# A change to a kernel

A Trainium2 kernel in Tile for eight cores. Each change is traced through the code before it is run; then its result is given, and at the end why.

## The inputs

From the reference program:

~~~python
kernel_name = 'mk_adj_resnorm_d1_adj_r2_9131c3'
_drawn_inputs = setup_float32
def setup_float32(seed: int=0):
    np.random.seed(seed)
    _w = jnp.asarray
    def _rec_inputs():
        import jax
        import jax.numpy as jnp
        _gk = jax.random.key(0)
        x = -0.0005963 + 1.001 * jax.random.normal(jax.random.fold_in(_gk, 1), (2048, 256), jnp.float32)
        _a = jax.random.bernoulli(jax.random.fold_in(_gk, 2), 0.00390625, (2048, 2048))
        _af = _a.astype(jnp.float32)
        adj = _af
        return (x, adj)
    x, adj = _rec_inputs()
    def _L0_gnn_setup():
        import jax, jax.numpy as jnp
        import numpy as np
        N = 3072
        D_IN = 256
        D_OUT = 256
        DENSITY = 0.005
        key = jax.random.key(0)
        ks = jax.random.split(key, 12)
        x = jax.random.normal(ks[0], (N, D_IN), dtype=jnp.float32)
        adj_a = (jax.random.uniform(ks[1], (N, N)) < DENSITY).astype(jnp.float32)
        adj_b = (jax.random.uniform(ks[2], (N, N)) < DENSITY).astype(jnp.float32)
        W_sa = jax.random.normal(ks[3], (D_IN, D_OUT), dtype=jnp.float32) * (1.414 / np.sqrt(D_IN + D_OUT))
        a_sa = jax.random.normal(ks[4], (1, 2 * D_OUT), dtype=jnp.float32) * (1.414 / np.sqrt(1 + 2 * D_OUT))
        stdv = 1.0 / np.sqrt(D_OUT)
        W_gcnb = jax.random.uniform(ks[5], (D_IN, D_OUT), minval=-stdv, maxval=stdv, dtype=jnp.float32)
        b_gcnb = jax.random.uniform(ks[6], (D_OUT,), minval=-stdv, maxval=stdv, dtype=jnp.float32)
        s = 1.0 / np.sqrt(2 * D_IN)
        Wa = jax.random.uniform(ks[7], (1, 2 * D_IN), minval=-s, maxval=s, dtype=jnp.float32)
        ba = jax.random.uniform(ks[8], (1,), minval=-s, maxval=s, dtype=jnp.float32)
        Wb = jax.random.uniform(ks[9], (1, 2 * D_IN), minval=-s, maxval=s, dtype=jnp.float32)
        bb = jax.random.uniform(ks[10], (1,), minval=-s, maxval=s, dtype=jnp.float32)
        return {'x': x, 'adj_a': adj_a, 'adj_b': adj_b, 'W_sa': W_sa, 'a_sa': a_sa, 'W_gcnb': W_gcnb, 'b_gcnb': b_gcnb, 'Wa': Wa, 'ba': ba, 'Wb': Wb, 'bb': bb}
    _L0_gnn_all = _L0_gnn_setup()
    _L0_gnn_in = {k: v for k, v in _L0_gnn_all.items() if k in ('W_sa', 'a_sa', 'W_gcnb', 'b_gcnb', 'Wa', 'ba', 'Wb', 'bb')}
    del _L0_gnn_all
    return {'x': x, 'adj': adj, 'L0_gnn_W_sa': _L0_gnn_in['W_sa'], 'L0_gnn_a_sa': _L0_gnn_in['a_sa'], 'L0_gnn_W_gcnb': _L0_gnn_in['W_gcnb'], 'L0_gnn_b_gcnb': _L0_gnn_in['b_gcnb'], 'L0_gnn_Wa': _L0_gnn_in['Wa'], 'L0_gnn_ba': _L0_gnn_in['ba'], 'L0_gnn_Wb': _L0_gnn_in['Wb'], 'L0_gnn_bb': _L0_gnn_in['bb']}
def setup_float32(seed=0):
    import zlib
    import numpy as np
    out = dict(_drawn_inputs(seed))
    spreads = {}
    factors = {'L0_gnn_a_sa': 2.762, 'L0_gnn_b_gcnb': 8.0, 'L0_gnn_Wa': 2.769}
    for name, (base, spread) in spreads.items():
        noise = np.random.default_rng([zlib.crc32(name.encode()), seed]).standard_normal(out[name].shape)
        drawn = base * np.exp(spread * noise) if base else spread * noise
        out[name] = jnp.asarray(drawn.astype(out[name].dtype))
    for name, factor in factors.items():
        out[name] = (out[name] * factor).astype(out[name].dtype)
    return out
def setup_inputs():
    return {k: jnp.asarray(v).astype(jnp.bfloat16) for k, v in setup_float32(0).items()}
~~~

## The kernel

This version passes the check below.

~~~python
import concourse.bass as bass
import concourse.tile as tile
from concourse import mybir
from concourse.libnrt import PhysicalAddress, get_dma_mask_from_physical, logical_to_physical_core_id
from concourse.masks import make_identity
F32 = mybir.dt.float32
BF = mybir.dt.bfloat16
ALU = mybir.AluOpType
ACTF = mybir.ActivationFunctionType
ENG = mybir.EngineType
GROUPS = [list(range(8))]
GS = 258
HS = 258
def input_shard_spec():
    return {
        "adj": (("core_a", "core_b", "hbm"), None),
        "x": (("core_a", "core_b", "hbm"), None),
    }
def kernel(tc, ins, outs):
    nc = tc.nc
    x, adj = ins["x"], ins["adj"]
    W, a = ins["L0_gnn_W_sa"], ins["L0_gnn_a_sa"]
    Wg, bg = ins["L0_gnn_W_gcnb"], ins["L0_gnn_b_gcnb"]
    Wa, ba, Wb, bb = ins["L0_gnn_Wa"], ins["L0_gnn_ba"], ins["L0_gnn_Wb"], ins["L0_gnn_bb"]
    out = outs[0]
    with (
        tc.sbuf_pool(name="const", bufs=1) as cp,
        tc.sbuf_pool(name="work", bufs=2) as wp,
        tc.psum_pool(name="ps_tr", bufs=2) as ptr,
        tc.psum_pool(name="ps_acc", bufs=1) as pacc,
        tc.manual_schedule(engines={ENG.PE, ENG.SP, ENG.Activation, ENG.DVE, ENG.Pool}),
    ):
        xo = cp.tile([128, 2, 256], BF, name="xo")
        W_sb = cp.tile([128, 2, 256], BF, name="W_sb")
        Wg_sb = cp.tile([128, 2, 256], BF, name="Wg_sb")
        adj_sb = [[cp.tile([128, 1024], BF, name=f"adj{t}{g}") for g in range(2)] for t in range(2)]
        a_row = cp.tile([1, 512], BF, name="a_row")
        wrow = cp.tile([8, 128], BF, name="wrow")
        brow = cp.tile([1, 258], BF, name="brow")
        adj_v = adj.rearrange("(p t) (g j) -> t g p j", t=2, g=2)
        nc.gpsimd.dma_start(out=a_row[:], in_=a[:, :])
        nc.gpsimd.dma_start(out=wrow[0:4, :], in_=Wa.rearrange("o (h f) -> (o h) f", h=4))
        nc.sync.dma_start(out=xo[:], in_=x.rearrange("(p t) d -> p t d", t=2))
        nc.sync.dma_start(out=W_sb[:], in_=W.rearrange("(k p) o -> p k o", p=128))
        nc.sync.dma_start(out=Wg_sb[:], in_=Wg.rearrange("(k p) o -> p k o", p=128))
        for t in range(2):
            for g in range(2):
                nc.sync.dma_start(out=adj_sb[t][g][:], in_=adj_v[t, g])
        wu = cp.tile([128, 128], BF, name="wu")
        nc.vector.memset(wu[:], 0.0)
        mhalf = cp.tile([128, 1], F32, name="mhalf")
        nc.vector.memset(mhalf[:], -0.5)
        ones = cp.tile([1, 128], BF, name="ones")
        nc.vector.memset(ones[:], 1.0)
        ident = cp.tile([128, 128], BF, name="ident")
        make_identity(nc, ident[:])
        nc.gpsimd.dma_start(out=wrow[4:8, :], in_=Wb.rearrange("o (h f) -> (o h) f", h=4))
        warm = cp.tile([128, 1], F32, name="warm")
        nc.scalar.activation(out=warm[:], in_=mhalf[:], func=ACTF.Exp)
        my_g = [cp.tile([128, GS], BF, name=f"my_g{t}") for t in range(2)]
        my_h = [cp.tile([128, HS], BF, name=f"my_h{t}") for t in range(2)]
        my_s = cp.tile([128, 2], F32, name="my_s")
        all_s = cp.tile([128, 8, 2], F32, name="all_s")
        all_g = [cp.tile([128, 8, GS], BF, name=f"all_g{t}") for t in range(2)]
        all_h = [cp.tile([128, 8, HS], BF, name=f"all_h{t}") for t in range(2)]
        y_all = [cp.tile([128, 8, 256], BF, name=f"y_all{t}") for t in range(2)]
        for t in range(2):
            nc.vector.memset(my_h[t][:, 256:HS], 0.0)
        wu_ps = pacc.tile([128, 128], F32, name="U0")
        def busy(n):
            for _ in range(n):
                nc.tensor.matmul(wu_ps[:], lhsT=wu[:], rhs=wu[:], start=True, stop=True)
        busy(19)
        with tc.collective(
            replica_groups=GROUPS,
            shared_outs=[t[:] for t in (all_s, *all_g, *all_h, *y_all)],
            sems=8,
        ) as cc:
            def spread(sem, every, mine, pattern="R p d -> S p R d"):
                inc = cc.remote_dma_broadcast_einops(every, mine, remote_sem=cc.sems[sem], repeat=pattern)
                cc.wait_inc(cc.sems[sem], inc, acquire=[every])
            def to_rank0(pieces, before):
                for arm in tc.SwitchCoreId([ENG.Pool, ENG.SP, ENG.DVE]):
                    rank = arm.logical % 8
                    chip = arm.logical - rank
                    def phys(lg):
                        return logical_to_physical_core_id(lg, arm.node_id_4, trn_type="TRN2")
                    root = phys(chip)
                    for (t, ps, sem), ahead in zip(pieces, before):
                        if ahead:
                            ahead()
                        if rank:
                            pa = PhysicalAddress.from_phys(root, node_id=arm.node_id_4)
                            cc.remote_dma(
                                y_all[t][ps, rank, :], y_all[t][ps, 0, :], remote_sem=cc.sems[sem], pid=pa.pnc,
                                routing_id=pa.rid, dma_engine_mask=get_dma_mask_from_physical(arm.pa.phys, root))
                        else:
                            inc = sum(get_dma_mask_from_physical(phys(chip + r), root).bit_count() for r in range(1, 8))
                            cc.wait_inc(cc.sems[sem], inc, acquire=[y_all[t][ps]])
                            nc.sync.dma_start(out=out.rearrange("(r p t) d -> t p r d", r=8, t=2)[t][ps], in_=y_all[t][ps])
            xoT = [cp.tile([128, 2, 128], BF, name=f"xoT{k}") for k in range(2)]
            aB = [pacc.tile([128, 256], F32, name=n) for n in ("U1", "misc")]
            def spread_a(l):
                nc.tensor.matmul(aB[l][:], lhsT=ones[:], rhs=a_row[:, l * 256 : (l + 1) * 256], start=True, stop=True)
            for k in range(2):
                ps = ptr.tile([128, 2, 128], BF, name="aT_ps")
                for t in range(2):
                    nc.tensor.transpose(ps[:, t, :], xo[:, t, k * 128 : (k + 1) * 128], ident[:])
                nc.scalar.copy(out=xoT[k][:], in_=ps[:])
            spread_a(1)
            spread_a(0)
            wT = pacc.tile([128, 2, 2, 2], BF, name="tps")
            nc.tensor.transpose(wT[:].rearrange("p l h k -> p (l h k)"), wrow[:], ident[0:8, 0:8])
            busy(1)
            w32 = cp.tile([128, 2, 2], F32, name="w32")
            junk = [cp.tile([128, 256], F32, name=f"junk{k}") for k in range(2)]
            def fold_a(l, k):
                nc.vector.scalar_tensor_tensor(
                    out=junk[k][:], in0=W_sb[:, k, :], scalar=1.0, in1=aB[l][:],
                    op0=ALU.mult, op1=ALU.mult, accum_out=w32[:, k, l : l + 1],
                )
            for k in range(2):
                fold_a(1, k)
            cols = cp.tile([128, 2, 2, 3], BF, name="cols")
            nc.vector.tensor_copy(out=cols[:, 0, :, 2:3], in_=w32[:, :, 1:2])
            nc.vector.tensor_copy(out=cols[:, :, :, 0:2].rearrange("p h k l -> p l h k"), in_=wT[:])
            fold_a(0, 0)
            G = [pacc.tile([128, 260], F32, name=f"G{t}") for t in range(2)]
            U = [pacc.tile([128, 260], F32, name=f"U{t}") for t in range(2)]
            def own(ps, t, cols, first=True, ks=(0, 1)):
                for k in ks:
                    nc.tensor.matmul(ps, lhsT=xoT[k][:, t, :], rhs=cols[:, k, :],
                                     start=(first and k == 0), stop=(k == 1), skip_group_check=True)
            own(G[0][:, 0:256], 0, Wg_sb)
            nc.scalar.copy(out=my_g[0][:, 0:256], in_=G[0][:, 0:256])
            own(G[1][:, 0:256], 1, Wg_sb, ks=(0,))
            rows = ptr.tile([128, 2, 3], F32, name="aT_ps")
            for t in range(2):
                own(rows[:, t], t, cols[:, 0], first=(t == 0))
            nc.vector.tensor_scalar(out=my_s[:], in0=rows[:, :, 2], scalar1=-0.99, scalar2=None, op0=ALU.mult)
            spread(7, all_s[:], my_s[:])
            for t in range(2):
                nc.vector.tensor_copy(out=my_g[t][:, 256:258], in_=rows[:, t, 0:2])
            spread(0, all_g[0][:], my_g[0][:])
            own(G[1][:, 0:256], 1, Wg_sb, ks=(1,))
            nc.scalar.copy(out=my_g[1][:, 0:256], in_=G[1][:, 0:256])
            spread(1, all_g[1][:], my_g[1][:])
            own(U[0][:, 0:256], 0, W_sb)
            fold_a(0, 1)
            own(U[1][:, 0:256], 1, W_sb)
            q = cp.tile([128, 2, 1], F32, name="q")
            nc.scalar.activation(out=q[:, :, 0], in_=my_s[:], func=ACTF.Exp, scale=0.01 / 0.99)
            wlB = cp.tile([128, 2, 128], BF, name="wlB")
            nc.vector.tensor_copy(out=wlB[:], in_=w32[:, :, 0:1].to_broadcast([128, 2, 128]))
            for t in range(2):
                nc.vector.tensor_copy(out=my_h[t][:, 256:257], in_=q[:, t])
                nc.scalar.activation(out=my_h[t][:, 0:256], in_=U[t][:, 0:256], func=ACTF.Copy, scale=q[:, t])
                spread(2 + t, all_h[t][:], my_h[t][:])
            nc.gpsimd.dma_start(out=brow[:, 0:256], in_=bg.rearrange("(o f) -> o f", o=1))
            nc.gpsimd.dma_start(out=brow[:, 256:257], in_=ba.rearrange("(o f) -> o f", o=1))
            nc.gpsimd.dma_start(out=brow[:, 257:258], in_=bb.rearrange("(o f) -> o f", o=1))
            aT = [[cp.tile([128, 2, 4, 128], BF, name=f"aT{t}{g}") for g in range(2)] for t in range(2)]
            eT = [[cp.tile([128, 2, 4, 128], BF, name=f"eT{t}{g}") for g in range(2)] for t in range(2)]
            E1 = [cp.tile([128, 2, 4, 2, 128], BF, name=f"E{g}") for g in range(2)]
            def transposes(t, g):
                ps = (ptr if t == 0 else pacc).tile([128, 2, 4, 128], BF, name="aT_ps" if t == 0 else f"U{g}")
                for b in range(2):
                    for r in range(4):
                        nc.tensor.transpose(
                            ps[:, b, r, :],
                            adj_sb[t][g][:, r * 256 : (r + 1) * 256].rearrange("p (q b) -> p b q", b=2)[:, b, :],
                            ident[:])
                nc.vector.tensor_copy(out=aT[t][g][:], in_=ps[:])
            transposes(0, 0)
            slB = pacc.tile([128, 260], F32, name="misc")
            for k in range(2):
                nc.tensor.matmul(slB[:, 0:256], lhsT=wlB[:, k], rhs=xoT[k][:].rearrange("p t i -> p (t i)"),
                                 start=(k == 0), stop=(k == 1), skip_group_check=True)
            for t in range(2):
                own(slB[:, 256 + t : 257 + t], t, wlB[:, :, 0:1], False)
            transposes(0, 1)
            Gs = [pacc.tile([128, 260], F32, name=f"G{t}") for t in range(2)]
            transposes(1, 0)
            transposes(1, 1)
            for t in range(2):
                nc.tensor.matmul(Gs[t][:, 0:258], lhsT=ones[:], rhs=brow[:], start=True, stop=False, skip_group_check=True)
            for t in range(2):
                own(Gs[t][:, 256:258], t, cols[:, 1, :, 0:2], False)
            el = cp.tile([128, 2], F32, name="el")
            nc.scalar.activation(out=el[:], in_=slB[:, 256:258], func=ACTF.Exp, scale=0.01)
            eps = cp.tile([128, 2], F32, name="eps")
            nc.vector.tensor_scalar(out=eps[:], in0=el[:], scalar1=1e-5, scalar2=None, op0=ALU.mult)
            def bound(g, b, rs):
                for r4 in rs:
                    nc.scalar.activation(out=E1[g][:, b, r4].rearrange("p t i -> p (t i)"), in_=slB[:, 0:256],
                                         func=ACTF.Exp, scale=-0.99, bias=all_s[:, g * 4 + r4, b : b + 1])
            mk = [[cp.tile([128, 2, 4, 128], BF, name=f"mk{t}{g}") for g in range(2)] for t in range(2)]
            def mask(t, g):
                nc.vector.tensor_scalar(out=mk[t][g][:], in0=aT[t][g][:], scalar1=0.0, scalar2=None, op0=ALU.not_equal)
            def weights(t, g, b=slice(0, 2)):
                nc.vector.tensor_tensor(
                    out=eT[t][g][:, b].rearrange("p b r i -> p (b r) i"), in0=mk[t][g][:, b].rearrange("p b r i -> p (b r) i"),
                    in1=E1[g][:, b, :, t, :].rearrange("p b r i -> p (b r) i"), op=ALU.min)
            Us = [(pacc.tile([128, 129], F32, name=f"U{t}"), ptr.tile([128, 128], F32, name="aT_ps")) for t in range(2)]
            def agg(t, b, g):
                for r4 in range(4):
                    nc.tensor.matmul(Gs[t][:, 0:258], lhsT=aT[t][g][:, b, r4, :], rhs=all_g[b][:, g * 4 + r4, 0:258],
                                     start=False, stop=(b == 1 and g == 1 and r4 == 3), skip_group_check=True)
            def attend(t, g, part):
                ps, sl = Us[t][part], (slice(128, 257), slice(0, 128))[part]
                for b in range(2):
                    for r4 in range(4):
                        nc.tensor.matmul(ps[:], lhsT=eT[t][g][:, b, r4, :], rhs=all_h[b][:, g * 4 + r4, sl],
                                         start=(g == 0 and b == 0 and r4 == 0), stop=(g == 1 and b == 1 and r4 == 3))
            att = cp.tile([128, 2, 2], F32, name="att")
            iatt = cp.tile([128, 2, 2], F32, name="iatt")
            zg = [cp.tile([128, 256], F32, name=f"zg{t}") for t in range(2)]
            def gate():
                for t in range(2):
                    nc.scalar.activation(out=att[:, t], in_=Gs[t][:, 256:258], func=ACTF.Tanh, scale=0.5)
                nc.vector.tensor_scalar(out=att[:], in0=att[:], scalar1=0.5, scalar2=0.5, op0=ALU.mult, op1=ALU.add)
                nc.vector.tensor_scalar(out=iatt[:, 1], in0=att[:, :, 0], scalar1=1e-30, scalar2=None, op0=ALU.max)
                nc.vector.reciprocal(out=iatt[:, 0], in_=iatt[:, 1])
                nc.vector.tensor_tensor(out=iatt[:, 1], in0=iatt[:, 0], in1=eps[:], op=ALU.mult)
                for t in range(2):
                    nc.scalar.activation(out=zg[t][:], in_=Gs[t][:, 0:256], func=ACTF.Copy, scale=att[:, t, 1:2])
            hs = [slice(128, 256), slice(0, 128)]
            z = [cp.tile([128, 256], F32, name=f"z{t}") for t in range(2)]
            th = [cp.tile([128, 256], F32, name=f"th{t}") for t in range(2)]
            y = [cp.tile([128, 256], F32, name=f"y{t}") for t in range(2)]
            den = [cp.tile([128, 2], F32, name=f"den{t}") for t in range(2)]
            st = [cp.tile([128, 2, 6], F32, name=f"st{t}") for t in range(2)]
            mv = [cp.tile([128, 2], F32, name=f"mv{t}") for t in range(2)]
            ve = [cp.tile([128, 1], F32, name=f"ve{t}") for t in range(2)]
            rstd = [cp.tile([128, 1], F32, name=f"rstd{t}") for t in range(2)]
            def steps(t):
                def norm():
                    nc.vector.tensor_scalar(out=den[t][:, 0:1], in0=Us[t][0][:, 128:129], scalar1=iatt[:, 0, t : t + 1],
                                            scalar2=iatt[:, 1, t : t + 1], op0=ALU.mult, op1=ALU.add)
                def inv():
                    nc.vector.reciprocal(out=den[t][:, 1:2], in_=den[t][:, 0:1])
                def comb(h):
                    s = hs[h]
                    nc.vector.scalar_tensor_tensor(out=z[t][:, s], in0=Us[t][h][:, 0:128], scalar=den[t][:, 1:2],
                                                   in1=zg[t][:, s], op0=ALU.mult, op1=ALU.add)
                    nc.scalar.activation(out=th[t][:, s], in_=z[t][:, s], func=ACTF.Tanh, scale=0.5)
                def resid(s):
                    nc.vector.scalar_tensor_tensor(out=y[t][:, s], in0=th[t][:, s], scalar=0.5, in1=xo[:, t, s],
                                                   op0=ALU.mult, op1=ALU.add)
                def stats(h):
                    nc.vector.bn_stats(out=st[t][:, h, :], in_=y[t][:, hs[h]])
                def aggr():
                    nc.vector.bn_aggr(out=mv[t][:], in_=st[t][:])
                def root():
                    nc.vector.tensor_scalar(out=ve[t][:], in0=mv[t][:, 1:2], scalar1=1e-5, scalar2=None, op0=ALU.add)
                def power():
                    nc.gpsimd.tensor_tensor(out=rstd[t][:], in0=ve[t][:], in1=mhalf[:], op=ALU.pow)
                def emit():
                    nc.vector.tensor_scalar(out=y_all[t][:, 0, :], in0=y[t][:], scalar1=mv[t][:, 0:1],
                                            scalar2=rstd[t][:], op0=ALU.subtract, op1=ALU.mult)
                return {"norm": norm, "inv": inv, "z0": lambda: comb(0), "z1": lambda: comb(1),
                        "y0": lambda: resid(hs[0]), "y1": lambda: resid(hs[1]),
                        "s0": lambda: stats(0), "s1": lambda: stats(1), "aggr": aggr, "root": root, "power": power, "emit": emit}
            def finish():
                f = [steps(t) for t in range(2)]
                for step in ("0norm 0inv 0z0 0z1 1norm 0y0 1inv 0y1 1z0 0s0 0s1 0aggr 1z1 0root 0power 1y0 1y1 0emit 1s0 1s1 "
                             "1aggr 1root").split():
                    f[int(step[0])][step[1:]]()
                def last():
                    f[1]["power"]()
                    f[1]["emit"]()
                to_rank0([(0, slice(0, 128), 4), (1, slice(0, 64), 5), (1, slice(64, 128), 6)], [None, last, None])
            for g in range(2):
                for t in range(2):
                    mask(t, g)
            bound(0, 0, range(4))
            bound(0, 1, range(4))
            for b in range(2):
                for t in range(2):
                    for g in range(2):
                        agg(t, b, g)
            weights(0, 0)
            weights(1, 0)
            bound(1, 0, range(4))
            for t in range(2):
                weights(t, 1, slice(0, 1))
            bound(1, 1, range(4))
            for t in range(2):
                weights(t, 1, slice(1, 2))
            gate()
            for t in range(2):
                for g in range(2):
                    for part in range(2):
                        attend(t, g, part)
            finish()
~~~

## The check

Each version is built for the chip and then run in the instruction-level simulator with its race detector on. The run must end, and the outputs must be finite and agree with the reference within bounds. A version can fail by a data race, a semaphore race, a deadlock, NaN or inf, wrong values, a read of memory that it has not written, or a refusal by the build. The simulator fills memory that was never written with NaN and refuses most reads of bytes that still belong to an earlier tile. Tile gives a tile its slot at its first write; tiles of one tag take their slots in the order in which the code first writes them, while other ready work may be reordered; a deadlock over slots is found when the kernel is built.

## Change 1, to the kernel above

~~~diff
--- before.py
+++ after.py
@@ -46,6 +46,11 @@
         for t in range(2):
             for g in range(2):
                 nc.sync.dma_start(out=adj_sb[t][g][:], in_=adj_v[t, g])
+                if (t, g) == (0, 0):
+                    nc.sync.dma_start(out=wrow[4:8, :], in_=Wb.rearrange("o (h f) -> (o h) f", h=4))
+        nc.sync.dma_start(out=brow[:, 0:256], in_=bg.rearrange("(o f) -> o f", o=1))
+        nc.sync.dma_start(out=brow[:, 256:257], in_=ba.rearrange("(o f) -> o f", o=1))
+        nc.sync.dma_start(out=brow[:, 257:258], in_=bb.rearrange("(o f) -> o f", o=1))
         wu = cp.tile([128, 128], BF, name="wu")
         nc.vector.memset(wu[:], 0.0)
         mhalf = cp.tile([128, 1], F32, name="mhalf")
@@ -54,7 +59,6 @@
         nc.vector.memset(ones[:], 1.0)
         ident = cp.tile([128, 128], BF, name="ident")
         make_identity(nc, ident[:])
-        nc.gpsimd.dma_start(out=wrow[4:8, :], in_=Wb.rearrange("o (h f) -> (o h) f", h=4))
         warm = cp.tile([128, 1], F32, name="warm")
         nc.scalar.activation(out=warm[:], in_=mhalf[:], func=ACTF.Exp)
         my_g = [cp.tile([128, GS], BF, name=f"my_g{t}") for t in range(2)]
@@ -109,9 +113,6 @@
                 nc.scalar.copy(out=xoT[k][:], in_=ps[:])
             spread_a(1)
             spread_a(0)
-            wT = pacc.tile([128, 2, 2, 2], BF, name="tps")
-            nc.tensor.transpose(wT[:].rearrange("p l h k -> p (l h k)"), wrow[:], ident[0:8, 0:8])
-            busy(1)
             w32 = cp.tile([128, 2, 2], F32, name="w32")
             junk = [cp.tile([128, 256], F32, name=f"junk{k}") for k in range(2)]
             def fold_a(l, k):
@@ -119,21 +120,23 @@
                     out=junk[k][:], in0=W_sb[:, k, :], scalar=1.0, in1=aB[l][:],
                     op0=ALU.mult, op1=ALU.mult, accum_out=w32[:, k, l : l + 1],
                 )
-            for k in range(2):
-                fold_a(1, k)
-            cols = cp.tile([128, 2, 2, 3], BF, name="cols")
-            nc.vector.tensor_copy(out=cols[:, 0, :, 2:3], in_=w32[:, :, 1:2])
-            nc.vector.tensor_copy(out=cols[:, :, :, 0:2].rearrange("p h k l -> p l h k"), in_=wT[:])
-            fold_a(0, 0)
             G = [pacc.tile([128, 260], F32, name=f"G{t}") for t in range(2)]
             U = [pacc.tile([128, 260], F32, name=f"U{t}") for t in range(2)]
-            def own(ps, t, cols, first=True, ks=(0, 1)):
-                for k in ks:
+            def own(ps, t, cols, first=True):
+                for k in range(2):
                     nc.tensor.matmul(ps, lhsT=xoT[k][:, t, :], rhs=cols[:, k, :],
                                      start=(first and k == 0), stop=(k == 1), skip_group_check=True)
             own(G[0][:, 0:256], 0, Wg_sb)
             nc.scalar.copy(out=my_g[0][:, 0:256], in_=G[0][:, 0:256])
-            own(G[1][:, 0:256], 1, Wg_sb, ks=(0,))
+            for k in range(2):
+                fold_a(1, k)
+            cols = cp.tile([128, 2, 2, 3], BF, name="cols")
+            nc.vector.tensor_copy(out=cols[:, 0, :, 2:3], in_=w32[:, :, 1:2])
+            wT = pacc.tile([128, 2, 2, 2], BF, name="tps")
+            nc.tensor.transpose(wT[:].rearrange("p l h k -> p (l h k)"), wrow[:], ident[0:8, 0:8])
+            nc.vector.tensor_copy(out=cols[:, :, :, 0:2].rearrange("p h k l -> p l h k"), in_=wT[:])
+            own(G[1][:, 0:256], 1, Wg_sb)
+            nc.scalar.copy(out=my_g[1][:, 0:256], in_=G[1][:, 0:256])
             rows = ptr.tile([128, 2, 3], F32, name="aT_ps")
             for t in range(2):
                 own(rows[:, t], t, cols[:, 0], first=(t == 0))
@@ -141,24 +144,19 @@
             spread(7, all_s[:], my_s[:])
             for t in range(2):
                 nc.vector.tensor_copy(out=my_g[t][:, 256:258], in_=rows[:, t, 0:2])
-            spread(0, all_g[0][:], my_g[0][:])
-            own(G[1][:, 0:256], 1, Wg_sb, ks=(1,))
-            nc.scalar.copy(out=my_g[1][:, 0:256], in_=G[1][:, 0:256])
-            spread(1, all_g[1][:], my_g[1][:])
-            own(U[0][:, 0:256], 0, W_sb)
-            fold_a(0, 1)
-            own(U[1][:, 0:256], 1, W_sb)
+                spread(t, all_g[t][:], my_g[t][:])
+            for k in range(2):
+                fold_a(0, k)
+            wlB = cp.tile([128, 2, 128], BF, name="wlB")
+            nc.vector.tensor_copy(out=wlB[:], in_=w32[:, :, 0:1].to_broadcast([128, 2, 128]))
             q = cp.tile([128, 2, 1], F32, name="q")
             nc.scalar.activation(out=q[:, :, 0], in_=my_s[:], func=ACTF.Exp, scale=0.01 / 0.99)
-            wlB = cp.tile([128, 2, 128], BF, name="wlB")
-            nc.vector.tensor_copy(out=wlB[:], in_=w32[:, :, 0:1].to_broadcast([128, 2, 128]))
-            for t in range(2):
+            def own_h(t):
+                own(U[t][:, 0:256], t, W_sb)
+                nc.scalar.activation(out=my_h[t][:, 0:256], in_=U[t][:, 0:256], func=ACTF.Copy, scale=q[:, t])
+            def send_h(t):
                 nc.vector.tensor_copy(out=my_h[t][:, 256:257], in_=q[:, t])
-                nc.scalar.activation(out=my_h[t][:, 0:256], in_=U[t][:, 0:256], func=ACTF.Copy, scale=q[:, t])
                 spread(2 + t, all_h[t][:], my_h[t][:])
-            nc.gpsimd.dma_start(out=brow[:, 0:256], in_=bg.rearrange("(o f) -> o f", o=1))
-            nc.gpsimd.dma_start(out=brow[:, 256:257], in_=ba.rearrange("(o f) -> o f", o=1))
-            nc.gpsimd.dma_start(out=brow[:, 257:258], in_=bb.rearrange("(o f) -> o f", o=1))
             aT = [[cp.tile([128, 2, 4, 128], BF, name=f"aT{t}{g}") for g in range(2)] for t in range(2)]
             eT = [[cp.tile([128, 2, 4, 128], BF, name=f"eT{t}{g}") for g in range(2)] for t in range(2)]
             E1 = [cp.tile([128, 2, 4, 2, 128], BF, name=f"E{g}") for g in range(2)]
@@ -171,14 +169,18 @@
                             adj_sb[t][g][:, r * 256 : (r + 1) * 256].rearrange("p (q b) -> p b q", b=2)[:, b, :],
                             ident[:])
                 nc.vector.tensor_copy(out=aT[t][g][:], in_=ps[:])
+            own_h(0)
             transposes(0, 0)
+            for t in range(2):
+                send_h(t)
+            transposes(0, 1)
+            own_h(1)
             slB = pacc.tile([128, 260], F32, name="misc")
             for k in range(2):
                 nc.tensor.matmul(slB[:, 0:256], lhsT=wlB[:, k], rhs=xoT[k][:].rearrange("p t i -> p (t i)"),
                                  start=(k == 0), stop=(k == 1), skip_group_check=True)
             for t in range(2):
                 own(slB[:, 256 + t : 257 + t], t, wlB[:, :, 0:1], False)
-            transposes(0, 1)
             Gs = [pacc.tile([128, 260], F32, name=f"G{t}") for t in range(2)]
             transposes(1, 0)
             transposes(1, 1)
@@ -206,9 +208,9 @@
                 for r4 in range(4):
                     nc.tensor.matmul(Gs[t][:, 0:258], lhsT=aT[t][g][:, b, r4, :], rhs=all_g[b][:, g * 4 + r4, 0:258],
                                      start=False, stop=(b == 1 and g == 1 and r4 == 3), skip_group_check=True)
-            def attend(t, g, part):
+            def attend(t, b, part):
                 ps, sl = Us[t][part], (slice(128, 257), slice(0, 128))[part]
-                for b in range(2):
+                for g in range(2):
                     for r4 in range(4):
                         nc.tensor.matmul(ps[:], lhsT=eT[t][g][:, b, r4, :], rhs=all_h[b][:, g * 4 + r4, sl],
                                          start=(g == 0 and b == 0 and r4 == 0), stop=(g == 1 and b == 1 and r4 == 3))
@@ -273,23 +275,20 @@
             for g in range(2):
                 for t in range(2):
                     mask(t, g)
-            bound(0, 0, range(4))
-            bound(0, 1, range(4))
+            for b in range(2):
+                for g in range(2):
+                    bound(g, b, range(4))
             for b in range(2):
                 for t in range(2):
                     for g in range(2):
                         agg(t, b, g)
-            weights(0, 0)
-            weights(1, 0)
-            bound(1, 0, range(4))
-            for t in range(2):
-                weights(t, 1, slice(0, 1))
-            bound(1, 1, range(4))
-            for t in range(2):
-                weights(t, 1, slice(1, 2))
+            for b in range(2):
+                for g in range(2):
+                    for t in range(2):
+                        weights(t, g, slice(b, b + 1))
             gate()
             for t in range(2):
-                for g in range(2):
+                for b in range(2):
                     for part in range(2):
-                        attend(t, g, part)
+                        attend(t, b, part)
             finish()
~~~

### Trace

1. The diff, hunk by hunk.
 - Loads: `wrow[4:8]` moves from the gpsimd queue to the sync queue after `adj_sb[0][0]`. The three `brow` pieces move to the sync queue after the adjacency.
 - The old gpsimd `wrow[4:8]` load goes.
 - `wT` (tag `tps`), its transpose and `busy(1)` leave their early place.
 - The early `fold_a(1, k)`, `cols` writes and `fold_a(0, 0)` move behind `own(G[0])`. `own` loses `ks`, so `G[1]` is one unbroken pair, followed at once by the copy into `my_g[1]`.
 - `spread(0)` and `spread(1)` sit in one loop. Both `fold_a(0, k)` follow, then `wlB` and `q`.
 - The H loop becomes `own_h(t)` (PE into `U[t]`, ScalarE into `my_h[t][:, 0:256]`) and `send_h(t)` (VectorE into column 256, then `spread(2 + t)`).
 - Calls: `own_h(0)`, `transposes(0, 0)`, `send_h(0)`, `send_h(1)`, `transposes(0, 1)`, `own_h(1)`, then `slB`.
 - `attend` takes `b` and loops `g`. `bound`, `weights` and the attend calls run `b` outermost.

2. Loads. Does anything read `wrow` or `brow` before all bytes are there? `wrow` rows 0:4 come from the gpsimd load of `Wa`, rows 4:8 from the sync load, and the transpose of `wrow[:]` is traced later. `brow` columns 0:256, 256:257 and 257:258 make 258, and the `ones` by `brow` matmul is far below. The Trainium skill's DMA page says a queue does not order completions, but the waits come from dependencies on these tiles. This closes.

3. `cols` and `wT`. `fold_a(1, 0)` and `fold_a(1, 1)` write `w32[:, 0, 1]` and `w32[:, 1, 1]` from `aB[1]` (tag `misc`). The copy to `cols[:, 0, :, 2:3]` reads just those two. The copy from `wT` fills `cols[:, :, :, 0:2]`. `rows` reads `cols[:, 0]`, columns 0 to 2, all written. `own(slB, ...)` and `own(Gs, ...)` read `wlB` and `cols[:, 1, :, 0:2]`, also written. `wlB` needs `w32[:, :, 0:1]`; `fold_a(0, 0)` and `fold_a(0, 1)` both stand above it.

4. G group. `own(G[1])` now has k=0 with `start` and k=1 with `stop`, all in the bank of tag `G1`; `rows` is in a `ptr` bank. Could the `start` of `rows` clear a foreign bit? The PSUM page of the Trainium skill gives the cleared region as one bank by quadrants, and no other group is open in that bank. Inside it, t=0 starts and t=1 writes other columns without `start`, so its k=0 overwrites and its k=1 adds. Sound.

5. PSUM slots. Is there a cycle?
 - Tag `U0`: `wu_ps`, `U[0]`, `transposes(1, 0)`, `Us[0][0]`. With `busy(1)` gone, `wu_ps` ends at `busy(19)`.
 - Tag `U1`: `aB[0]`, `U[1]`, `transposes(1, 1)`, `Us[1][0]`. `U[1]` in `own_h(1)` waits for `fold_a(0, 1)`, which needs no later PE work.
 - Tag `misc`: `aB[1]`, then `slB`, waiting for `fold_a(1, 1)`.
 - Tag `aT_ps`, two slots: xo k=0, xo k=1, `rows`, `transposes(0, 0)`, `transposes(0, 1)`, then `Us[0][1]` and `Us[1][1]`. The fifth waits for VectorE to finish with `rows`, which is traced earlier.
 No slot waits on later work, so the order is acyclic.

6. G sends. `spread(0)` reads `my_g[0]`: columns 0:256 by ScalarE after `own(G[0])`, 256:258 by the loop's own copy. `spread(1)` reads `my_g[1]`: 0:256 by the copy right after `own(G[1])`, 256:258 by the copy on the second trip. All 258 columns are written before each send.

7. H sends, the same question: who has written `my_h[t][:]`, 258 columns, before `spread(2 + t)`?
 - t=0: the opening memset writes 256:258. `own_h(0)` writes 0:256 through `nc.scalar.activation(out=my_h[t][:, 0:256], ...)`. `send_h(0)` writes 256:257 from `q[:, 0]`. The send follows, so it is complete.
 - t=1: the loop `for t in range(2): send_h(t)` runs right after `transposes(0, 0)`. At that line `my_h[1]` has columns 256:258 from the memset and 256:257 from this `send_h`. Columns 0:256 have one writer in the whole kernel, the activation in `own_h(1)`, and `own_h(1)` is called only after `transposes(0, 1)`, below the send.

8. Could the broadcast still wait for that activation? Dependencies are taken from accesses as they are traced. When `remote_dma_broadcast_einops(every, mine, ...)` is traced with `mine = my_h[1][:]`, the earlier writers of that tile are the memset and the column copy, both on VectorE. The later activation is therefore recorded as a write after a read: it must wait for the send, not the send for it. Nothing else fills the 256 columns under that name; `my_h[1]` is a tile of its own in `const`, not a reuse of another tile. The send therefore reads 128 partitions by 256 bf16 never written, on all eight ranks and on every schedule.

9. Where the bytes go. Those columns land in `all_h[1][:, rank, 0:256]` on each core. `attend(t, 1, part)` takes `all_h[1]` columns 128:257 and 0:128 as the moving operand, so the NaN fill would reach the attention matmuls. The unwritten read by the send comes before any of that arithmetic.

10. Remaining places. `attend`: the first matmul of a part is b=0, g=0, r4=0 with `start`; the last is b=1, g=1, r4=3 with `stop`; the two calls for b are contiguous enough, since each part has its own bank. `bound` runs (g,b) = (0,0), (1,0), (0,1), (1,1) and `weights` in the same b order, reading `E1[g][:, b]` already traced. `eT[t][g]` has both b halves before attention. The final `to_rank0` is untouched.

11. Weighing. Loads, slots, accumulation groups and the reordered loops hold. The one fault is `send_h(1)` standing above `own_h(1)`: the broadcast of `my_h[1][:]` reads 256 columns that have no writer yet, certain on every schedule. The forecast is a failure as a read of never-written memory; NaN at the attention matmuls is the same fault seen later, should the transfer itself go unflagged.

Verdict before the run: it reads memory that it has not written, or goes out of bounds (chance of passing: 3 in 100).

### Result

The version read memory that it had not written, or went out of bounds.

~~~text
concourse.bass_interp.WorkerFailure: Worker process crashed during simulation: 1 (exit code 1), 2 (exit code 1), 4 (exit code 1), 5 (exit code 1)
Worker 1 raised RuntimeError: Attempt to read data for sbuf tensor my_h1_147 (id: 24) accessed memory that's partially uninitialized
(The other workers' errors are in this exception's `raised`, and on stderr.)
~~~

## Trying a fix

Step 7 found this fault: the message's `my_h1_147` is `my_h[1]`, whose columns 0:256 are unwritten when `send_h(1)` broadcasts it. The repair must trace `own_h(1)` before that send; splitting the loop keeps `send_h(0)` early and every other moved line.

~~~diff
--- before.py
+++ after.py
@@ -172,8 +172,8 @@
             own_h(0)
             transposes(0, 0)
-            for t in range(2):
-                send_h(t)
+            send_h(0)
             transposes(0, 1)
             own_h(1)
+            send_h(1)
             slB = pacc.tile([128, 260], F32, name="misc")
             for k in range(2):
~~~

The second send now follows the activation that fills columns 0:256 and the copy into column 256, so all 258 columns have writers before the read. Semaphore slots and send order stay 7, 0, 1, 2, 3. `U[1]` waits only for `fold_a(0, 1)`, traced above it, and no new tile or bank appears. The remaining risk is a second fault in the reordered attention loops that the early crash hid; their flags and slots look sound. Chance of passing: 91 in 100.

The patched version passed the check.

The pass confirms the cause and that nothing else fails the check; the patched version was not run on a chip. The patch cures the fault. It gives up `send_h(1)` ahead of `transposes(0, 1)`; by the code, calling `own_h(1)` above the loop would serve too (not run). "`U[1]` waits only for `fold_a(0, 1)`" is false: `fold_a(0, 0)` also reads `aB[0]`. Column 257 comes from the memset, not from the two named writers.

## Why change 1 failed

Tile takes dependencies from the traced order, so a send must stand below every producer of what it reads. Before the change each trip of one loop held the activation and then `spread(2 + t)`, which protected both sends.

By the code a chip would be harmed too (not run): the broadcast would push stale bytes into `all_h[1]`, which `attend(t, 1, part)` uses as moving operand.

The trace in hindsight. The forecast was right, for the right cause. Steps 7 and 8 decided it, and both hold: one lists the writers of the sent tile, the other closes the hope of a later wait.

Step 1 is false in one detail: it says that the attend calls run `b` outermost, but the new loop there is `for t in range(2):` with `for b in range(2):` inside it; of the three that step 1 names, only `bound` and `weights` run `b` outermost. This slip does not touch the fault.

The result settles the doubt in step 11: the read itself is flagged, on the sender's side, before NaN reaches the sums. The patched version leaves the loads, the accumulation groups and the attention loops of the change as they were and passes, which agrees with the findings on them.

To carry over. When a produce-and-send loop is split into a producer call and a send call that are placed separately, list for each index which traced line writes every column of the sent tile before the send.
